# A change to a kernel

A Trainium2 kernel in raw Bass. Each change is traced through the code before it is run; then its result is given, and at the end why.

## The inputs

The reference program's inputs, by name, type and shape:

~~~text
x: float32 [6250, 256]
src: int32 [100000]
dst: int32 [100000]
L0_gnn_W: float32 [256, 256]
L0_gnn_bias: float32 [256]
L0_mix_Wqkv: float32 [256, 768]
L0_mix_Wproj: float32 [256, 256]
L0_mix_bproj: float32 [256]
L0_mix_ln_g: float32 [256]
L0_mix_ln_b: float32 [256]
L0_mix_Wg1: float32 [256, 64]
L0_mix_bg1: float32 [64]
L0_mix_Wg2: float32 [64, 256]
L0_mix_bg2: float32 [256]
L0_ffn_attention_mask: float32 [8, 1, 1, 512]
L0_ffn_wr: float32 [256, 1]
L0_ffn_br: float32 [1]
L0_ffn_w1: float32 [256, 1024]
L0_ffn_b1: float32 [1024]
L0_ffn_w2: float32 [1024, 256]
L0_ffn_b2: float32 [256]
~~~

## The kernel

This version passes the check below. Parts that the changes do not touch are left out, as marked.

~~~python
import struct
from contextlib import ExitStack
import concourse.bass as bass
from concourse import mybir
F32 = mybir.dt.float32
BF16 = mybir.dt.bfloat16
I32 = mybir.dt.int32
ALU = mybir.AluOpType
ACT = mybir.ActivationFunctionType
AX = mybir.AxisListType
NODES, C, EDGES = 6250, 256, 100000
P = 125
NW = NODES // P
NPAIR = NW // 2
EP, EC = 125, EDGES // 125
GH = C // 4
HID = 4 * C
HC = HID // 128
KEEP = NODES // 2 - 1
EPS = 1e-5
TILE = 128
# ... lines 22 to 31 stand in the diff
NHIST = EC // HCH
RUN = 4
COLBITS, ROWBITS = 13, 7
NOROW, NOWIN, BASE = 127, 63, 0x20000000
# ... lines 36 to 53 stand in the diff
EARLY = 768
KT_BANK = (4, 5)
EARLY_LOG = 8
SPRAY = 112
SPILL = 4
def gps_layer(nc, x, src, dst, W, bias, Wqkv, Wproj, bproj, ln_g, ln_b, Wg1, bg1, Wg2, bg2,
              wr, br, w1, b1, w2, b2, out):
    table = nc.dram_tensor("table", (NODES, PART), BF16, kind="Internal").ap()
    ctx = ExitStack()
    with ctx:
        def sb(name, shape, dt=F32):
            return ctx.enter_context(nc.sbuf_tensor(name, shape, dt))
        def sem(name):
            return ctx.enter_context(nc.semaphore(name))
        bank = [ctx.enter_context(nc.psum_tensor(f"bank{i}", [128, 512], F32)) for i in range(8)]
# ... lines 69 to 84 left out
        onehot_g = onehot[:, :, :].rearrange("p (g u) r -> p g (u r)", u=GROUP)
        gath_g = gath[:, :, :].rearrange("p (g u) c -> p g (u c)", u=GROUP)
# ... lines 87 to 95 left out
        part_f = sb("part_f", [128, 1])
# ... lines 97 to 99 left out
        ident = sb("ident", [128, 128])
# ... lines 101 to 103 left out
        ones = sb("ones", [128, 256])
        zeros_b = sb("zeros_b", [128, 264], BF16)
        zeros = zeros_b[:, :].bitcast(F32)
# ... lines 107 to 110 left out
        proj = sb("proj", [128, 2, C])
        Wg1_in = sb("Wg1_in", [128, 2, GH])
        Wg1_g = sb("Wg1_g", [128, 2, GH])
        Wg2_b = sb("Wg2_b", [GH + 1, C])
        w1_sb = sb("w1_sb", [128, 2, HID])
        w2_sb = sb("w2_sb", [128, HC, C])
        lng = sb("lng", [128, 2])
# ... lines 118 to 124 stand in the diff
        br_bc = sb("br_bc", [P, 1])
        bn = sb("bn", [P, 2, 6])
        mean_n = sb("mean_n", [P, NW])
        var = sb("var", [P, NW])
        rstd = sb("rstd", [P, NW])
        nmr = sb("nmr", [P, NW])
# ... lines 131 to 133 left out
        nwt = sb("nwt", [P, 3, NW])
        cnt = spent_all[:, 0 * NW:1 * NW]
        til = spent_all[:, 1 * NW:2 * NW]
        til_i = spent_all[:, 2 * NW:3 * NW].bitcast(I32)
        pad = spent_all[:, 3 * NW:4 * NW]
        pad_i = spent_all[:, 4 * NW:5 * NW].bitcast(I32)
        fill = spent_all[:, 6 * NW:7 * NW]
        scan = spent_all[:, 5 * NW:6 * NW]
        group_end = sb("group_end", [1, NW + 2], I32)
# ... lines 143 to 152 stand in the diff
        row_f = sb("row_f", [1, C])
        ones_b = sb("ones_b", [65, 128], BF16)
        rows_b = sb("rows_b", [65, C], BF16)
        rows_h = sb("rows_h", [65, C], BF16)
        row_part = sb("row_part", [1, C], BF16)
        ek = xn
        vv_all = sb("vv", [128, 2, 2, 129])
        vv = vv_all[0:P, :, :, :]
# ... lines 161 to 167 stand in the diff
        wz1 = sb("wz1", [P, 1])
        x1 = keyA[0:P, 1 * C:2 * C]
        z = keyA[0:P, 2 * C:3 * C]
        zw = keyA[0:P, 3 * C:4 * C]
        zT = vv_all[:, :, :, :].rearrange("p a b n -> p (a b n)")[:, 0:2 * P].rearrange("p (c n) -> p c n", c=2)
        hid = keyB[:, 0:HC * P].rearrange("p (k n) -> p k n", k=HC)
# ... lines 174 to 180 left out
        mask = spent[:, 4 * NW:7 * NW].rearrange("p (a w) -> p a w", a=3)
        scr = spent[:, 11 * NW:(11 + LEVELS) * NW].rearrange("p (a w) -> p a w", a=LEVELS)
        csum = sb("csum", [P, LEVELS])
        eqsum = sb("eqsum", [P, 1])
        thr = sb("thr", [P, 2])
        want = sb("want", [P, 2])
# ... lines 187 to 203 stand in the diff
        held = [of[:, :, :].rearrange("p a c -> p (a c)") for of in (w1_sb, w2_sb)]
        def turned_x(m, ahead=1):
            n = ahead * 2 * P
            if m < HELD:
                flat = held[m // 8][:, m % 8 * 2 * P:m % 8 * 2 * P + n]
                return flat.rearrange("p (w c n) -> p w c n", w=ahead, c=2)
            return xnT[:, m:m + ahead, :, :]
        x_v = x.rearrange("(p w) c -> p w c", w=NW)
# ... lines 212 to 217 stand in the diff
            for lo, hi in halves:
                sp.dma_start(e_int[lo:hi, :], src_v[lo:hi, :]).then_inc(s["edges"], 16)
            for lo, hi in halves:
                sp.dma_start(col_of[lo:hi, 0:EC], dst_v[lo:hi, :]).then_inc(s["edges"], 16)
            for q in range(NXL):
                for lo, hi in halves:
                    sp.dma_start(big_g[lo:hi, q * XCH:(q + 1) * XCH, :],
                                 x_v[lo:hi, q * XCH:(q + 1) * XCH, :]).then_inc(s_x[q], 16)
            late = [
                (proj[:, :, :], Wproj.rearrange("(c p) n -> p c n", p=128)),
                (bproj_bc[:, :], bproj.rearrange("(a n) -> a n", a=1).to_broadcast([P, C])),
                (b2_bc[:, :], b2.rearrange("(a n) -> a n", a=1).to_broadcast([P, C])),
                (wr_bc[:, :], wr.rearrange("n a -> a n").to_broadcast([P, C])),
                (br_bc[:, :], br.rearrange("(a n) -> a n", a=1).to_broadcast([P, 1])),
            ]
            for to, of in late:
                sp.dma_start(to, of).then_inc(s["wload"], 16)
            with nc.allow_non_contiguous_dma(reason="a short vector onto partitions"):
                sp.dma_start(b1_sb[:, :], b1.rearrange("(c p) -> p c", p=128)).then_inc(s["wload"], 16)
            sp.wait_ge(s["hist"], NHIST + 1)
            sp.wait_ge(s["xstore"], HELD)
            for n in range(2):
                sp.dma_start(big_t[:, n * 8:(n + 1) * 8, 0:2 * P],
                             held[n][:, 0:8 * 2 * P].rearrange("p (w c) -> p w c", w=8)).then_inc(s["moved"], 16)
            sp.wait_ge(s["moved"], 32)
# ... lines 243 to 257 stand in the diff
            def indices(i, part):
                lo, hi = IDX_PARTS[part]
                sp.dma_start(idx_stage[:, lo * GROUP:hi * GROUP],
                             col_of[:, bass.ds(i * NB + lo * GROUP, (hi - lo) * GROUP)]).then_inc(s_idx[part], 16)
            def landed(i, k):
                for j in range(k * GROUP, (k + 1) * GROUP):
                    sp.wait_ge(s_slot[j], i * 16 + 16)
                sp.sem_inc(s["arrived"], 1)
            for part in range(len(IDX_PARTS)):
                indices(0, part)
            with sp.Fori(0, rounds - 1) as i:
                for part, (lo, hi) in enumerate(IDX_PARTS):
                    for k in range(lo, hi):
                        landed(i, k)
                    indices(i + 1, part)
            for k in range(ROUND):
                landed(rounds - 1, k)
            for g in range(NW // OUTW):
                sp.wait_ge(s["final"], (g + 1) * OUTW)
                sp.dma_start(out_v[0:SPRAY, g * OUTW:(g + 1) * OUTW, :],
                             big_g[0:SPRAY, g * OUTW:(g + 1) * OUTW, :]).then_inc(s["outs"], 16)
            sp.wait_ge(s["outs"], 2 * 16 * (NW // OUTW))
        @block.gpsimd
        def _(g):
            g.iota(iota_i[:, :], pattern=[[1, 128]], base=0, channel_multiplier=0).then_inc(s["const"], 1)
            g.iota(part_i[:, :], pattern=[[0, 1]], base=0, channel_multiplier=1).then_inc(s["const"], 1)
            g.memset(ident[:, :], 0.0).then_inc(s["const"], 1)
            g.memset(ones[:, :], 1.0).then_inc(s["const"], 1)
            g.memset(zeros[:, :], 0.0).then_inc(s["const"], 1)
            g.memset(vv_all[:, :, :, 128:129], 1.0).then_inc(s["const"], 1)
            g.wait_ge(s["const"], 6)
            g.affine_select(out=ident[:, :], in_=ident[:, :], compare_op=ALU.not_equal, fill=1.0, base=0,
                            pattern=[[-1, 128]], channel_multiplier=1).then_inc(s["const2"], 1)
            g.affine_select(out=lower[:, :], in_=ones[:, 0:128], compare_op=ALU.is_gt, fill=0.0, base=0,
                            pattern=[[1, 128]], channel_multiplier=-1).then_inc(s["const2"], 1)
            g.affine_select(out=heads[:, :], in_=ones[:, 0:128], compare_op=ALU.is_ge, fill=0.0, base=0,
                            pattern=[[-32, 4], [0, 32]], channel_multiplier=1).then_inc(s["const2"], 1)
            g.wait_ge(s["const2"], 3)
# ... lines 296 to 329 stand in the diff
                        for j in range(k * GROUP, (k + 1) * GROUP):
                            g.indirect_dma_start(
                                out=gath[:, j, :], out_offset=None, in_=table[:, :],
                                in_offset=bass.IndirectOffsetOnAxis(ap=idx_stage[:, j:j + 1],
# ... lines 334 to 340 stand in the diff
                (qkv[:, :, :], Wqkv.rearrange("(c p) n -> p c n", p=128)),
                (Wg1_in[:, :, :], Wg1.rearrange("(c p) n -> p c n", p=128)),
# ... lines 343 to 355 stand in the diff
                if w % XCH == 0:
                    a.wait_ge(s_x[w // XCH], 32)
                if w >= SPILL:
                    a.wait_ge(s["bn"], w - SPILL + 1)
                a.activation(unused(xn)[:, w % SPILL, :], big_g[0:P, w, :], ACT.Identity, scale=-1.0 / C,
                             accum_out=mean_n[:, w:w + 1]).then_inc(s["bn"], 1)
            for w in range(NW):
                a.wait_ge(s["bn"], w + 1)
                if w >= SPILL:
                    a.wait_ge(s["bna"], w - SPILL + 1)
                a.activation(unused(h_s)[:, w % SPILL, :], big_g[0:P, w, :], ACT.Square, bias=mean_n[:, w:w + 1],
                             accum_out=var[:, w:w + 1]).then_inc(s["bna"], 1)
            a.wait_ge(s["wmain"], 16 * 9)
            for c in range(2):
                a.activation(Wg1_g[:, c, :], Wg1_in[:, c, :], ACT.Identity, scale=lng[:, c:c + 1]).then_inc(s["wev"], 1)
            a.wait_ge(s["wtp"], 1)
            a.activation(WT[:, :, :], bank[0][:, :].rearrange("p (c n) -> p c n", c=2), ACT.Copy).then_inc(s["wev"], 1)
            a.activation(WqT[:, :, :], bank[1][:, :].rearrange("p (c n) -> p c n", c=2), ACT.Copy).then_inc(s["wev"], 1)
            a.wait_ge(s["stats"], 1)
            def scaled(m):
                if m >= 2:
                    a.wait_ge(s["tp"], m - 1)
                a.activation(xn[:, m % 2, :], big_g[0:P, m, :], ACT.Identity, bias=nmr[:, m:m + 1],
                             scale=rstd[:, m:m + 1]).then_inc(s["xn"], 1)
            def stored(m):
                a.wait_ge(s["tp"], m + 1)
                if m == HELD:
                    a.wait_ge(s["hist"], NHIST + 1)
                a.activation(turned_x(m)[:, 0, :, :], bank[m % 2][:, 0:2 * P].rearrange("p (c n) -> p c n", c=2),
                             ACT.Copy).then_inc(s["xstore"], 1)
            def hidden_out(m):
                j = m % 2
                a.wait_ge(s["hid"], m + 1)
# ... lines 389 to 426 stand in the diff
                if m >= 2:
                    a.wait_ge(s["ctxp"], m - 1)
                a.activation(ek[:, j, :], bank[4 + j][0:P, 0:C], ACT.Exp).then_inc(s["ekv"], 1)
                a.activation(vv[:, j, :, 0:128], bank[4 + j][0:P, C:2 * C].rearrange("p (h n) -> p h n", h=2),
                             ACT.Copy).then_inc(s["ekv"], 1)
            a.wait_ge(s["normd"], 1)
# ... lines 433 to 447 stand in the diff
                a.wait_ge(s["xm"], m + 1)
                a.dma_start(xt[:, j, :], x_v[:, bass.ds(m, 1), :].rearrange("p a c -> p (a c)")).then_inc(s_xt[j], 16)
            def hidden(m):
                a.wait_ge(s["ztp"], m + 2)
                a.activation(zT[:, :, :], bank[4][:, 0:2 * P].rearrange("p (c n) -> p c n", c=2),
                             ACT.Copy).then_inc(s["zT"], 1)
                for k in range(HC):
# ... lines 455 to 457 left out
                    a.activation(hid[:, k, :], bank[5 + k // 4][:, (k % 4) * P:(k % 4 + 1) * P], ACT.Gelu_apprx_tanh,
                                 bias=b1_sb[:, k:k + 1]).then_inc(s["gelu"], 1)
            def window(w, j, first=False, last=False):
                if not last:
                    loads(w + 1, 1 - j)
                if not first:
# ... lines 464 to 470 stand in the diff
                window(i * 2 + 2, 0)
            window(NW - 1, 1, last=True)
            hidden(NW - 1)
            for g in range(NW // OUTW):
                a.wait_ge(s["final"], (g + 1) * OUTW)
                a.dma_start(out_v[SPRAY:P, g * OUTW:(g + 1) * OUTW, :],
                            big_g[SPRAY:P, g * OUTW:(g + 1) * OUTW, :]).then_inc(s["outs"], 16)
        @block.tensor
        def _(t):
            for n, free in (("selfused", 2), ("used", ROUND), ("op", 1), ("pp", 1), ("ztp", 1), ("yp", 1)):
                t.sem_inc(s[n], free)
            t.wait_ge(s["const2"], 5)
            t.matmul(bank[3][:, 0:NW], ident_b[:, :], zeros_b[:, 0:NW], start=True, stop=False, skip_group_check=True)
            def histogram(n):
                t.wait_ge(s["hotr"], n + 1)
# ... lines 486 to 488 left out
                last.then_inc(s["hist"], 1)
            histogram(0)
            t.wait_ge(s["wmain"], 16 * 9)
            for c in range(2):
                for o in range(2):
                    t.transpose(bank[0][:, c * C + o * 128:c * C + (o + 1) * 128],
                                W_in[:, o, c * 128:(c + 1) * 128], ident[:, :])
            for c in range(2):
                for o in range(2):
# ... lines 498 to 506 stand in the diff
            def turn(m):
                t.wait_ge(s["xn"], m + 1)
                if m >= 2:
                    t.wait_ge(s["xstore"], m - 1)
                for c in range(2):
                    last = t.transpose(bank[m % 2][:, c * P:(c + 1) * P], xn[:, m % 2, c * 128:(c + 1) * 128], ident[0:P, 0:P])
                last.then_inc(s["tp"], 1)
            def hidden(m):
# ... lines 515 to 522 stand in the diff
                last.then_inc(s["hid"], 1)
            def keys(i):
                if i >= NB_KT:
                    t.wait_ge(s["kmaxd"], i - NB_KT + 1)
                for half in range(2):
                    for c in range(2):
                        last = t.matmul(bank[KT_BANK[i % NB_KT]][:, half * 2 * P:(half + 1) * 2 * P].rearrange("p (w n) -> p w n", w=2),
                                        qkv[:, c, C + half * 128:C + (half + 1) * 128], turned_x(2 * i, 2)[:, :, c, :],
# ... lines 531 to 540 stand in the diff
                    t.wait_ge(s["gate"], m)
                for half in range(2):
                    last = t.matmul(bank[6][:, half * P:(half + 1) * P], Wg2_b[:, half * 128:(half + 1) * 128], hgT[:, m % 2, :],
                                    start=True, stop=True)
                last.then_inc(s["gps"], 1)
            turn(0)
            for m in range(NW):
                if m in HIST_AT:
                    histogram(2 + HIST_AT.index(m))
                if m == HIST_AT[1]:
                    t.matmul(bank[3][:, 0:NW], ident_b[:, :], zeros_b[:, 0:NW], start=False, stop=True,
                             skip_group_check=True).then_inc(s["hist"], 1)
                if m == HIST_AT[1] + 2:
                    t.wait_ge(s["nwt"], 1)
# ... lines 555 to 571 stand in the diff
            def keys_values(m):
                j = m % 2
                if m >= 2:
                    t.wait_ge(s["ekv"], 2 * (m - 1))
                for c in range(2):
                    t.matmul(bank[4 + j][0:P, 0:C], xnT[:, m, c, :], qkv[:, c, C:2 * C], start=c == 0, stop=False)
# ... lines 578 to 588 left out
            t.wait_ge(s["xstore"], NW)
            t.wait_ge(s["moved"], 32)
            t.wait_ge(s["rowsh"], 1)
            main(0)
            main(1)
            t.wait_ge(s["kmaxd"], NPAIR + 1)
            for half in range(2):
                last = t.transpose(bank[3][0:1, C + half * 128:C + (half + 1) * 128], kmax[:, half:half + 1], ident[:, :])
            last.then_inc(s["kmt"], 1)
            t.wait_ge(s["gate"], NW)
            for half in range(2):
                t.matmul(bank[6 + half][:, 0:129], ident[:, :], zeros[:, 0:129], start=True, stop=False, skip_group_check=True)
            t.wait_ge(s["kmr"], 1)
            for m in range(NW):
                if m == KEYS_AT:
                    t.wait_ge(s["sortd"], 1)
                    for b in range(COLS // 128):
                        last = t.transpose(bank[2 + b // 4][:, (b % 4) * 128:(b % 4 + 1) * 128],
                                           sorted_keys[:, b * 128:(b + 1) * 128], ident[:, :])
                    last.then_inc(s["keyp"], 1)
# ... lines 609 to 611 left out
                for n in (2 * m + 2, 2 * m + 3):
                    if n < NW:
                        main(n)
            contexts(NW - 1)
            for half in range(2):
                last = t.matmul(bank[6 + half][:, 0:129], ident[:, :], zeros[:, 0:129], start=False, stop=True, skip_group_check=True)
            last.then_inc(s["ctxd"], 1)
            def sums(w, j, nth):
                first = t.value_load(group_end[0:1, bass.ds(w, 1)], min_val=0, max_val=MAXG - 1)
                end = t.value_load(group_end[0:1, bass.ds(w + 1, 1)], min_val=1, max_val=MAXG)
                t.wait_ge(s_hself[j], nth * 16 + 16)
                t.wait_ge(s["x1"], w + 1)
                t.matmul(bank[0][0:P, 0:2 * C], ident_b[0:P, 0:P], hself[:, j, 0:2 * C],
                         start=True, stop=False, skip_group_check=True)
                t.matmul(bank[0][0:P, 0:C], ident_b[0:P, 0:P], hself[:, j, 2 * C:3 * C],
                         start=False, stop=False, skip_group_check=True).then_inc(s["selfused"], 1)
                def group(q):
                    t.wait_ge(s["oh"], q + 1)
                    t.wait_ge(s["arrived"], q + (ROUND + 1))
                    slots, hot_slots = bass.ds(q % ROUND, 1), bass.ds(q % HOTS, 1)
                    for u in range(GROUP):
                        for lo, hi in ((2 * C, 3 * C), (0, 2 * C)):
                            last = t.matmul(bank[0][0:P, 0:hi - lo],
                                            onehot_g[:, hot_slots, u * 128:u * 128 + P].rearrange("p a r -> p (a r)"),
                                            gath_g[:, slots, u * PART + lo:u * PART + hi].rearrange("p a c -> p (a c)"),
                                            start=False, stop=False, skip_group_check=True)
                    last.then_inc(s["used"], 1)
                with t.Fori(first, end) as q:
# ... lines 640 to 644 left out
            def attention(m):
                t.wait_ge(s["og"], m + 1)
                for half in range(2):
                    for c in range(2):
                        last = t.matmul(bank[1][:, half * P:(half + 1) * P], Wqc[:, c, half * 128:(half + 1) * 128],
                                        xnT[:, bass.ds(m, 1), c, :].rearrange("p a n -> p (a n)"), start=c == 0, stop=c == 1)
# ... lines 651 to 657 left out
            def turn_z(m):
                t.wait_ge(s["zed"], m + 1)
                t.wait_ge(s["zT"], m + 1)
                for c in range(2):
                    last = t.transpose(bank[4][:, c * P:(c + 1) * P], z[:, c * 128:(c + 1) * 128], ident[0:P, 0:P])
                last.then_inc(s["ztp"], 1)
            def up(m):
                t.wait_ge(s["zT"], m + 2)
                t.wait_ge(s["gelu"], m * HC + 1)
                for k in range(HC):
                    for c in range(2):
                        last = t.matmul(bank[5 + k // 4][:, (k % 4) * P:(k % 4 + 1) * P],
                                        w1_sb[:, c, k * 128:(k + 1) * 128], zT[:, c, :], start=c == 0, stop=c == 1)
                    if k % 4 == 3:
                        last.then_inc(s["hp"], 1)
            def down(m):
                t.wait_ge(s["yv"], m + 1)
                for k in range(HC):
                    if k % 4 == 0:
                        t.wait_ge(s["gelu"], m * HC + (k + 5))
                    last = t.matmul(bank[7][0:P, 0:C], hid[:, k, :], w2_sb[:, k, :], start=k == 0, stop=k == HC - 1)
                last.then_inc(s["yp"], 1)
            def window(w, j, nth, first=False, last=False):
# ... lines 681 to 684 left out
                    attention(w + 1)
                if not first:
                    up(w - 1)
                if not first:
                    down(w - 1)
                if not last:
# ... lines 691 to 697 stand in the diff
                for half in range(2):
                    last = t.matmul(bank[4][:, c * C + half * 128:c * C + (half + 1) * 128],
                                    WqT[:, half, c * 128:(c + 1) * 128], ctxn[:, half, :], start=True, stop=True)
            last.then_inc(s["wqcp"], 1)
            t.wait_ge(s["wqcd"], 1)
            attention(0)
            project(0)
            window(0, 0, 0, first=True)
            with t.Fori(0, NPAIR - 1) as i:
                window(i * 2 + 1, 1, i)
                window(i * 2 + 2, 0, i + 1)
            window(NW - 1, 1, NPAIR - 1, last=True)
            for n in range(SEARCH):
                t.wait_ge(s["csum"], n + 1)
                t.matmul(bank[0][0:P, 0:LEVELS], ones[0:P, 0:P], csum[:, :], start=True, stop=True).then_inc(s["cntp"], 1)
            t.wait_ge(s["csum"], SEARCH + 1)
            t.matmul(bank[0][0:P, 0:1], ones[0:P, 0:P], csum[:, 0:1], start=True, stop=True)
            t.matmul(bank[1][0:P, 0:1], lower[0:P, 0:P], eqsum[:, :], start=True, stop=True).then_inc(s["cntp"], 1)
# ... lines 716 to 719 left out
        def _(v):
            made = [0]
            def step(ins):
                made[0] += 1
                ins.then_inc(s["chain"], 1)
                v.wait_ge(s["chain"], made[0])
            v.wait_ge(s["const"], 6)
            step(nc.vector.memset(hgT[GH:GH + 1, :, :], 1.0))
            step(nc.vector.tensor_copy(iota_f[:, :], iota_i[:, :]))
            step(nc.vector.tensor_copy(iota_b[:, :], iota_f[:, :]))
            step(nc.vector.tensor_copy(part_f[:, :], part_i[:, :]))
# ... lines 731 to 733 left out
            v.wait_ge(s["edges"], 64)
# ... lines 735 to 741 left out
            def histogram(n, between=None):
                if n:
                    v.wait_ge(s["hist"], n)
# ... lines 745 to 751 left out
                last.then_inc(s["hotr"], 1)
            def split_row(rows, made_of, ready):
                v.wait_ge(s[made_of], ready)
                for k in range(3):
                    step(nc.vector.tensor_copy(rows[32 * k:32 * k + 1, :], row_f[:, :]))
                    if k < 2:
                        step(nc.vector.tensor_copy(row_part[:, :], row_f[:, :]))
                        step(nc.vector.tensor_tensor(row_f[:, :], row_f[:, :], row_part[:, :], ALU.subtract))
# ... lines 760 to 776 left out
                    step(nc.vector.tensor_tensor(sign_t[:, m:m + 1], sign_t[:, m:m + 1], sign_i[:, m:m + 1], ALU.bitwise_xor))
            step(nc.vector.tensor_scalar(sign_t[:, :], sign_t[:, :], 1, None, ALU.bitwise_and))
            step(nc.vector.tensor_copy(sign[:, :], sign_t[:, :]))
            step(nc.vector.tensor_scalar(sign[:, :], sign[:, :], -2.0, 1.0, ALU.mult, ALU.add))
            step(nc.vector.memset(keyA[:, :], EMPTY))
            step(nc.vector.tensor_scalar(e_int, e_int, COLBITS + ROWBITS, BASE, ALU.logical_shift_left, ALU.bitwise_or))
# ... lines 783 to 794 stand in the diff
            def peek():
                n = peeks[0]
                v.wait_ge(s["kT"], n + 1)
                nc.vector.tensor_reduce(kpart[:, n, :], bank[KT_BANK[n % NB_KT]][:, 0:4 * P].rearrange("p (h n) -> p h n", h=2),
                                        AX.X, ALU.max).then_inc(s["kmaxd"], 1)
                peeks[0] += 1
            def exchange(lo_in, hi_in, lo_out, hi_out, quarters=4, open_keys=True):
                nc.vector.tensor_tensor(lo_out, lo_in, hi_in, ALU.min).then_inc(s["chain"], 1)
                nc.vector.tensor_tensor(hi_out, lo_in, hi_in, ALU.max).then_inc(s["chain"], 1)
                made[0] += 2
                v.wait_ge(s["chain"], made[0])
                cur.reverse()
                if open_keys:
                    before = stages[0]
                    stages[0] += quarters
                    if peeks[0] < NPAIR and stages[0] >= PEEK * (peeks[0] - PEEK_FROM) - PEEK_LEAD:
                        peek()
                        if peeks[0] == NPAIR:
                            v.wait_ge(s["kmaxd"], NPAIR)
                            nc.vector.tensor_reduce(kmax[:, :], kpart[:, :, :].rearrange("p i h -> p h i"), AX.X,
                                                    ALU.max).then_inc(s["kmaxd"], 1)
                    if before < KMAX_AT <= stages[0]:
                        split_row(rows_b, "kmx", 1)
                        v.sem_inc(s["kmr"], 1)
# ... lines 819 to 826 left out
            def local_stage(k, e, lo, hi, open_keys=True):
                size = 1 << k
                a, b = (q[:, lo:hi] for q in cur)
                if e == k - 1:
                    a, b = (q.rearrange("p (n s) -> p n s", s=size) for q in (a, b))
                    back = a[:, :, size - 1:size // 2 - 1:-1] if size > 2 else a[:, :, 1:2]
                    exchange(a[:, :, 0:size // 2], back, b[:, :, 0:size // 2], b[:, :, size // 2:size],
                             (hi - lo) // 256, open_keys)
                else:
                    a, b = (q.rearrange("p (n two d) -> p n two d", two=2, d=1 << e) for q in (a, b))
                    exchange(a[:, :, 0, :], a[:, :, 1, :], b[:, :, 0, :], b[:, :, 1, :], (hi - lo) // 256, open_keys)
            local = [(k, e) for k in range(1, LOGF + 1) for e in range(k - 1, -1, -1)]
            early = [(k, e) for k, e in local if k <= EARLY_LOG]
            step(nc.vector.tensor_scalar(keyA[:, 0:EARLY], keyA[:, 0:EARLY], sign[:, 0:1], None, ALU.mult))
            def lead(lo, hi):
# ... lines 842 to 847 stand in the diff
            step(nc.vector.tensor_scalar(nwt[:, 0, :], var[:, :], EPS, None, ALU.add))
            inverse_sqrt(rstd[:, :], nwt[:, 0, :], nwt[:, 1, :])
            step(nc.vector.tensor_tensor(nmr[:, :], mean_n[:, :], rstd[:, :], ALU.mult))
            step(nc.vector.tensor_tensor(nwt[:, 0, :], var[:, :], rstd[:, :], ALU.mult))
            step(nc.vector.tensor_tensor(nwt[:, 0, :], nwt[:, 0, :], rstd[:, :], ALU.mult))
            step(nc.vector.tensor_scalar(nwt[:, 0, :], nwt[:, 0, :], EPS, None, ALU.add))
            inverse_sqrt(r2[:, :], nwt[:, 0, :], nwt[:, 1, :])
            v.sem_inc(s["stats"], 1)
# ... lines 856 to 858 left out
            split_row(rows_h, "wmain", 16 * 9)
            v.sem_inc(s["rowsh"], 1)
# ... lines 861 to 866 left out
            v.wait_ge(s["hist"], NHIST + 1)
            nc.vector.tensor_copy(deg[:, :], bank[3][0:P, 0:NW]).then_inc(s["nwt"], 1)
            v.wait_ge(s["nwt"], 1)
            step(nc.vector.tensor_scalar(nwt[:, 0, :], deg[:, :], 1.0, None, ALU.add))
            inverse_sqrt(norm[:, :], nwt[:, 0, :], nwt[:, 1, :])
            v.sem_inc(s["normd"], 1)
            v.wait_ge(s["cntp"], 1)
# ... lines 874 to 877 left out
            step(nc.vector.scalar_tensor_tensor(pad[:, :], til[:, :], float(GEDGE), cnt[:, :], ALU.mult, ALU.subtract))
            step(nc.vector.tensor_scalar(cnt[:, :], iota_f[:, 0:NW], -float(NOWIN), None, ALU.add))
            for k in range(GROUP):
                step(nc.vector.tensor_scalar(fill[:, :], pad[:, :], -float(TILE * k), part_f[:, :], ALU.add, ALU.is_gt))
# ... lines 882 to 886 left out
            step(nc.vector.tensor_tensor_scan(scan[:, :], ones[:, 0:NW], til[:, :], 0.0, ALU.mult, ALU.add))
            step(nc.vector.memset(group_end[:, 0:1], 0))
            step(nc.vector.tensor_copy(group_end[:, 1:NW], scan[0:1, 0:NW - 1]))
            step(nc.vector.tensor_scalar(group_end[:, NW + 1:NW + 2], scan[0:1, NW - 1:NW], 1.0 / ROUND,
                                         (ROUND - 1.0) / ROUND - 0.5 + 0.5 / ROUND, ALU.mult, ALU.add))
            step(nc.vector.tensor_scalar(group_end[:, NW:NW + 1], group_end[:, NW + 1:NW + 2], float(ROUND), None, ALU.mult))
# ... lines 893 to 918 left out
            assert peeks[0] == NPAIR and stages[0] > KMAX_AT
            assert cur[0] is sorted_keys
            v.sem_inc(s["sortd"], 1)
            v.wait_ge(s["keyp"], 1)
# ... lines 923 to 926 left out
            nc.vector.tensor_scalar(col_of[:, :].rearrange("q (p b) -> q b p", b=8), keys_i, (1 << COLBITS) - 1, None,
                                    ALU.bitwise_and).then_inc(s["tabs"], 1)
            step(nc.vector.tensor_scalar(cur[0][:, :].bitcast(I32).rearrange("q (b p) -> q b p", b=8), keys_i, COLBITS,
                                         (1 << ROWBITS) - 1, ALU.logical_shift_right, ALU.bitwise_and))
            nc.vector.tensor_copy(row_of[:, :].rearrange("q (p b) -> q b p", b=8),
                                  cur[0][:, :].bitcast(I32).rearrange("q (b p) -> q b p", b=8)).then_inc(s["tabs"], 1)
            v.wait_ge(s["tabs"], 2)
            for n in ("x1", "og", "yv"):
                v.sem_inc(s[n], 1)
            v.sem_inc(s["xm"], 2)
            def hots(m):
                first = v.value_load(group_end[0:1, bass.ds(m, 1)], min_val=0, max_val=MAXG - 1)
                end = v.value_load(group_end[0:1, bass.ds(m + 1, 1)], min_val=1, max_val=MAXG)
                with v.Fori(first, end) as q:
                    v.wait_ge(s["used"], q + (ROUND - HOTS + 1))
                    slots = bass.ds(q % HOTS, 1)
                    for u in range(GROUP):
                        last = nc.vector.tensor_scalar(
                            onehot_g[:, slots, u * 128:u * 128 + P].rearrange("p a r -> p (a r)"),
                            iota_b[:, 0:P], row_of[:, bass.ds(q * GROUP + u, 1)], None, ALU.is_equal)
                    last.then_inc(s["oh"], 1)
            def base_of(m):
                return big_g[0:P, bass.ds(m, 1), :].rearrange("p a c -> p (a c)")
            def gated(m):
                v.wait_ge(s["op"], m + 2)
                v.wait_ge(s["pp"], m + 1)
                nc.vector.scalar_tensor_tensor(ogT[:, :, :], big_g[:, bass.ds(m, 1), 0:2 * P].rearrange("p a (c n) -> p (a c) n", c=2),
# ... lines 954 to 961 left out
            def normed(w):
                wi = bass.ds(w, 1)
# ... lines 964 to 968 left out
                v.sem_inc(s["issued"], 1)
# ... lines 970 to 972 left out
                nc.vector.bn_stats(bn[:, 0, :], x1[:, :]).then_inc(s["st"], 1)
                v.wait_ge(s["st"], w * 2 + 1)
                v.sem_inc(s["issued"], 1)
                nc.vector.bn_aggr(mv2[:, :], bn[:, 0, :]).then_inc(s["st"], 1)
# ... lines 977 to 990 left out
                nc.vector.tensor_scalar(z[:, :], x1[:, :], mv2[:, 0:1], root, ALU.subtract, ALU.mult).then_inc(s["zed"], 1)
# ... lines 992 to 997 left out
            def fed(m):
                v.wait_ge(s["yp"], m + 2)
                nc.vector.tensor_tensor(y_all[:, bass.ds(m, 1), :].rearrange("p a c -> p (a c)"), bank[7][0:P, 0:C],
# ... lines 1001 to 1012 left out
            v.wait_ge(s["wload"], 16 * 8)
# ... lines 1014 to 1028 left out
            with v.Fori(0, NPAIR - 1) as i:
                window(i * 2 + 1, 1, i + 1)
                window(i * 2 + 2, 0, i + 1)
            window(NW - 1, 1, NPAIR, last=True)
# ... lines 1033 to 1045 left out
            for part in range(2):
# ... lines 1047 to 1052 left out
                for bit in range(DIGIT * ((TOP_STEPS, LOW_STEPS)[part] - 1), -1, -DIGIT):
                    step(nc.vector.tensor_scalar(tmp1[:, :], iota_f[0:P, 1:LEVELS + 1], float(1 << bit), thr[:, part:part + 1],
                                                 ALU.mult, ALU.add))
                    step(nc.vector.tensor_tensor(scr[:, :, :], half_k[:, part:part + 1, :].to_broadcast([P, LEVELS, NW]),
                                                 tmp1[:, :].rearrange("p (a n) -> p a n", n=1).to_broadcast([P, LEVELS, NW]),
# ... lines 1058 to 1060 left out
                    v.wait_ge(s["cntp"], 1 + counts)
# ... lines 1062 to 1068 left out
            step(nc.vector.tensor_tensor_scan(mask[:, 2, :], ones[0:P, 0:NW], mask[:, 1, :], 0.0, ALU.mult, ALU.add))
            v.wait_ge(s["cntp"], SEARCH + 2)
            step(nc.vector.tensor_scalar(tmp1[:, 0:1], bank[0][0:P, 0:1], -1.0, float(KEEP), ALU.mult, ALU.add))
            step(nc.vector.tensor_scalar(tmp1[:, 1:2], bank[1][0:P, 0:1], tmp1[:, 0:1], -1.0, ALU.subtract, ALU.mult))
# ... lines 1073 to 1076 left out
            for w in range(NW):
# ... lines 1078 to 1080 left out
                nc.vector.scalar_tensor_tensor(big_g[0:P, w, :], y_all[:, w, :], coef[:, w:w + 1], big_g[0:P, w, :],
                                               ALU.mult, ALU.add).then_inc(s["final"], 1)
# ... lines 1083 to 1100 left out
~~~

## The check

Each version is built for the chip and then run in the instruction-level simulator with its race detector on. The run must end, and the outputs must be finite and agree with the reference within bounds. A version can fail by a data race, a semaphore race, a deadlock, NaN or inf, wrong values, a read of memory that it has not written, or a refusal by the build. The simulator fills memory that was never written with NaN and refuses most reads of bytes that still belong to an earlier tile.

## Change 1, to the kernel above

~~~diff
--- before.py
+++ after.py
@@ -22,10 +22,10 @@
 COLS = 1024
 LOGF = 10
 NB = 20
-GROUP = 4
+GROUP = 2
 GEDGE = GROUP * TILE
 ROUND = NB // GROUP
-HOTS = 4
+HOTS = 8
 NOH = HOTS * GROUP
 MAXG = COLS // GROUP
 HCH = 200
@@ -36,18 +36,19 @@
 EMPTY = struct.unpack("<f", struct.pack("<I", BASE | NOWIN << COLBITS + ROWBITS | NOROW << COLBITS))[0]
 PART = 3 * C
 NEWTON = 3
+NPARTS = 3
 DIGIT = 3
 LEVELS = (1 << DIGIT) - 1
 LOW = 17
 TOP_STEPS, LOW_STEPS = 5, 6
 SEARCH = TOP_STEPS + LOW_STEPS
-IDX_PARTS = ((0, 2), (2, ROUND))
+IDX_PARTS = ((0, 4), (4, ROUND))
 NB_KT = 2
 PEEK_FROM, PEEK, PEEK_LEAD = 7, 17, 12
 KMAX_AT = PEEK * (NPAIR - 1 - PEEK_FROM) + 8
 HELD = 16
 HIST_AT = (6, 14)
-KEYS_AT = 40
+KEYS_AT = 42
 LEADS = (4, 9, 16)
 XCH = 10
 NXL = NW // XCH
@@ -118,7 +119,7 @@
         lnb = sb("lnb", [128, 2])
         lnb_wide = sb("lnb_wide", [128, 2, 128])
         b1_sb = sb("b1_sb", [128, HC])
-        bg1_bc = sb("bg1_bc", [P, GH])
+        bg1_t = sb("bg1_t", [GH, 1])
         bproj_bc = sb("bproj_bc", [P, C])
         b2_bc = sb("b2_bc", [P, C])
         wr_bc = sb("wr_bc", [P, C])
@@ -143,10 +144,8 @@
         xn = sb("xn", [P, 2, C])
         h_s = sb("h_s", [P, 2, C])
         h_res = sb("h_res", [P, 2, C])
-        parts = sb("parts", [P, 2, 3, C], BF16)
+        parts = sb("parts", [P, NPARTS, 3, C], BF16)
         hg = sb("hg", [P, 2, GH])
-        hgb = sb("hgb", [P, 2, GH])
-        hact = sb("hact", [P, 2, GH])
         hgT = sb("hgT", [GH + 1, 2, P])
         kmax = sb("kmax", [128, 2])
         kpart = sb("kpart", [128, NPAIR, 2])
@@ -161,7 +160,7 @@
         rden = sb("rden", [128, 2])
         ctxn = lnb_wide
         xt = h_s
-        hself = parts[:, :, :, :].rearrange("p j a c -> p j (a c)")
+        hself = parts[:, 0:2, :, :].rearrange("p j a c -> p j (a c)")
         ogT = W_in[:, 1, 0:2 * P].rearrange("p (c n) -> p c n", c=2)
         xb = W_in[0:P, 0, :]
         xm = keyA[0:P, 0 * C:1 * C]
@@ -187,17 +186,19 @@
         tmp1 = nwt[:, 0, 0:LEVELS]
         above = nwt[:, 1, 0:LEVELS + 1]
         coef = spent[:, 10 * NW:11 * NW]
-        names = ("edges wload wmain const const2 wprep wtp wev hotr hist stats normd rowsh nwt bn bna bg1 kps cntp chain sortd "
-                 "keyp tabs tabfree final issued outs xn tp hid main hgv hgb hact gtp ghT gps gate hev split hout xstore "
+        names = ("edges wload wmain const const2 wtp wev hotr hist stats normd rowsh nwt bn bna bg1 kps cntp chain sortd "
+                 "keyp tabs final issued outs xn tp hid main hgv gtp ghT gps gate hev mid split hout xstore "
                  "moved kT kmaxd cntd kmt kmx kmr kv ekv ctxp ctxd ctxn wqcp wqcd oh arrived used selfused "
                  "op og pp xb xm sum xh x1 st nt zed zwt ztp zT hp gelu yp yv base csum").split()
         s = {n: sem("s_" + n) for n in names}
         s_slot = [sem(f"s_slot{j}") for j in range(NB)]
         s_hself = [sem(f"s_hself{j}") for j in range(2)]
         s_xt = [sem(f"s_xt{j}") for j in range(2)]
-        s_tab = [sem(f"s_tab{j}") for j in range(2)]
+        s_tab = [sem(f"s_tab{j}") for j in range(NPARTS)]
         s_idx = [sem(f"s_idx{j}") for j in range(len(IDX_PARTS))]
         s_x = [sem(f"s_in{j}") for j in range(NXL)]
+        def tab_landed(m, n):
+            return 32 * len(range(n, m, NPARTS))
         block = ctx.enter_context(nc.Block())
         src_v = src.rearrange("(p j) -> p j", p=EP)
         dst_v = dst.rearrange("(p j) -> p j", p=EP)
@@ -212,6 +213,7 @@
         out_v = out.rearrange("(p w) c -> p w c", w=NW)
         tab_v = table.rearrange("(p w) c -> p w c", w=NW)
         OUTW = 5
+        row_parts = ((0, SPRAY), (SPRAY, P))
         @block.sync
         def _(sp):
             halves = ((0, SPRAY), (SPRAY, P))
@@ -243,15 +245,11 @@
             sp.wait_ge(s["kT"], HELD // 2)
             sp.dma_start(w1_sb[:, :, :], w1.rearrange("(c p) n -> p c n", p=128)).then_inc(s["wload"], 16)
             sp.dma_start(w2_sb[:, :, :], w2.rearrange("(c p) n -> p c n", p=128)).then_inc(s["wload"], 16)
-            sp.sem_inc(s["tabfree"], 2)
-            with sp.Fori(0, NPAIR) as i:
-                for j in range(2):
-                    sp.wait_ge(s["split"], i * 2 + (j + 3))
-                    sp.dma_start(tab_v[:, bass.ds(i * 2 + j, 1), :].rearrange("p a c -> p (a c)"),
-                                 parts[:, j, :, :].rearrange("p a c -> p (a c)")).then_inc(s_tab[j], 16)
-                for j in range(2):
-                    sp.wait_ge(s_tab[j], i * 16 + 16)
-                    sp.sem_inc(s["tabfree"], 1)
+            for m in range(NW):
+                n = m % NPARTS
+                sp.wait_ge(s["split"], m + 1)
+                for lo, hi in row_parts:
+                    sp.dma_start(tab_v[lo:hi, m, :], parts[lo:hi, n, :, :].rearrange("p a c -> p (a c)")).then_inc(s_tab[n], 16)
             sp.wait_ge(s["tabs"], 2)
             sp.sem_inc(s["arrived"], ROUND)
             rounds = sp.value_load(group_end[0:1, NW + 1:NW + 2], min_val=1, max_val=COLS // NB)
@@ -296,34 +294,22 @@
             g.affine_select(out=heads[:, :], in_=heads[:, :], compare_op=ALU.is_ge, fill=0.0, base=31,
                             pattern=[[32, 4], [0, 32]], channel_multiplier=-1).then_inc(s["const2"], 1)
             g.tensor_copy(ident_b[:, :], ident[:, :]).then_inc(s["const2"], 1)
-            g.sem_inc(s["split"], 2)
-            g.wait_ge(s["bg1"], 1)
-            with g.Fori(0, NPAIR) as i:
-                for j in range(2):
-                    g.wait_ge(s["hgv"], i * 2 + (j + 1))
-                    g.sem_inc(s["issued"], 1)
-                    g.tensor_tensor(hgb[:, j, :], hg[:, j, :], bg1_bc[:, :], ALU.add).then_inc(s["hgb"], 1)
-            with g.Fori(0, NPAIR) as i:
-                for j in range(2):
-                    w = i * 2 + j
-                    g.wait_ge(s["hev"], w + 3)
-                    g.sem_inc(s["issued"], 1)
-                    g.tensor_tensor(h_res[:, j, :], h_s[:, j, :], parts[:, j, 0, :], ALU.subtract).then_inc(s["hout"], 1)
-                    g.wait_ge(s["hout"], w * 2 + 1)
-                    g.sem_inc(s["issued"], 1)
-                    g.tensor_copy(parts[:, j, 1, :], h_res[:, j, :]).then_inc(s["hout"], 1)
-                    g.wait_ge(s["hout"], w * 2 + 2)
-                    g.sem_inc(s["issued"], 1)
-                    g.tensor_tensor(parts[:, j, 2, :], h_res[:, j, :], parts[:, j, 1, :], ALU.subtract).then_inc(s["split"], 1)
-            for j in range(2):
-                g.wait_ge(s_tab[j], 16 * NPAIR)
+            for m in range(NW):
+                j, n = m % 2, m % NPARTS
+                g.wait_ge(s["hev"], m + 1)
+                g.tensor_tensor(h_res[:, j, :], h_s[:, j, :], parts[:, n, 0, :], ALU.subtract).then_inc(s["hout"], 1)
+                g.wait_ge(s["mid"], m + 1)
+                g.wait_ge(s["hout"], m + 1)
+                g.tensor_tensor(parts[:, n, 2, :], h_res[:, j, :], parts[:, n, 1, :], ALU.subtract).then_inc(s["split"], 1)
+            for n in range(NPARTS):
+                g.wait_ge(s_tab[n], tab_landed(NW, n))
             g.wait_ge(s["tabs"], 2)
             rounds = g.value_load(group_end[0:1, NW + 1:NW + 2], min_val=1, max_val=COLS // NB)
             with g.Fori(0, rounds) as i:
                 for part, (lo, hi) in enumerate(IDX_PARTS):
                     g.wait_ge(s_idx[part], i * 16 + 16)
                     for k in range(lo, hi):
-                        if k == ROUND - 1:
+                        if k == ROUND - 4 // GROUP:
                             g.wait_ge(s["ctxd"], 1)
                         g.wait_ge(s["used"], i * ROUND + (k + 1))
                         g.sem_inc(s["issued"], 1)
@@ -334,7 +320,7 @@
                                                                     axis=0)).then_inc(s_slot[j], 16)
         @block.scalar
         def _(a):
-            for n, free in (("hev", 2), ("zT", 1), ("gelu", 1)):
+            for n, free in (("zT", 1), ("gelu", 1)):
                 a.sem_inc(s[n], free)
             first = [
                 (W_in[:, :, :], W.rearrange("(o p) i -> p o i", p=128)),
@@ -343,13 +329,13 @@
                 (Wg2_b[0:GH, :], Wg2),
                 (Wg2_b[GH:GH + 1, :], bg2.rearrange("(a n) -> a n", a=1)),
                 (row_f[:, :], bias.rearrange("(a n) -> a n", a=1)),
-                (bg1_bc[:, :], bg1.rearrange("(a n) -> a n", a=1).to_broadcast([P, GH])),
             ]
             for to, of in first:
                 a.dma_start(to, of).then_inc(s["wmain"], 16)
             with nc.allow_non_contiguous_dma(reason="two short vectors onto partitions"):
                 a.dma_start(lng[:, :], ln_g.rearrange("(c p) -> p c", p=128)).then_inc(s["wmain"], 16)
                 a.dma_start(lnb[:, :], ln_b.rearrange("(c p) -> p c", p=128)).then_inc(s["wmain"], 16)
+                a.dma_start(bg1_t[:, :], bg1.rearrange("(p a) -> p a", a=1)).then_inc(s["wmain"], 16)
             def unused(of):
                 return of[:, :, :].rearrange("p a c -> p (a c)").bitcast(BF16).rearrange("p (a c) -> p a c", a=SPILL)
             for w in range(NW):
@@ -389,38 +375,41 @@
                 a.activation(hg[:, j, :], bank[2][0:P, 0:GH], ACT.Identity,
                              scale=r2[:, m:m + 1]).then_inc(s["hgv"], 1)
             def activated(m):
-                a.wait_ge(s["hgb"], m + 1)
-                a.activation(hact[:, m % 2, :], hgb[:, m % 2, :], ACT.Gelu).then_inc(s["hact"], 1)
-            def gate_turned(m):
                 a.wait_ge(s["gtp"], m + 1)
-                a.activation(hgT[0:GH, m % 2, :], bank[7][0:GH, 0:P], ACT.Copy).then_inc(s["ghT"], 1)
+                a.activation(hgT[0:GH, m % 2, :], bank[7][0:GH, 0:P], ACT.Gelu, bias=bg1_t[:, :]).then_inc(s["ghT"], 1)
             def gate_out(m):
                 a.wait_ge(s["gps"], m + 1)
                 a.activation(big_g[:, m, 0:2 * P], bank[6][:, 0:2 * P], ACT.Tanh, scale=0.5).then_inc(s["gate"], 1)
             scaled(0)
             scaled(1)
             stored(0)
+            a.wait_ge(s["bg1"], 1)
             for m in range(NW):
                 if m + 1 < NW:
                     stored(m + 1)
+                if m:
+                    activated(m - 1)
                 hidden_out(m)
-                if m:
-                    gate_turned(m - 1)
                 if m + 2 < NW:
                     scaled(m + 2)
-                activated(m)
                 if m:
                     gate_out(m - 1)
-            gate_turned(NW - 1)
+            activated(NW - 1)
             gate_out(NW - 1)
             def h_out(m):
                 j = m % 2
+                n = m % NPARTS
                 a.wait_ge(s["main"], m + 1)
-                a.wait_ge(s["split"], m + 1)
-                a.wait_ge(s["tabfree"], m + 1)
+                if m >= 2:
+                    a.wait_ge(s["split"], m - 1)
+                if m >= NPARTS:
+                    a.wait_ge(s_tab[n], tab_landed(m, n))
                 a.activation(h_s[:, j, :], bank[j][0:P, 0:C], ACT.Identity, scale=norm[:, m:m + 1])
-                a.activation(parts[:, j, 0, :], bank[j][0:P, 0:C], ACT.Identity,
+                a.activation(parts[:, n, 0, :], bank[j][0:P, 0:C], ACT.Identity,
                              scale=norm[:, m:m + 1]).then_inc(s["hev"], 1)
+            def middle(m):
+                a.wait_ge(s["hout"], m + 1)
+                a.activation(parts[:, m % NPARTS, 1, :], h_res[:, m % 2, :], ACT.Copy).then_inc(s["mid"], 1)
             def exponents(m):
                 j = m % 2
                 a.wait_ge(s["kv"], m + 1)
@@ -433,15 +422,18 @@
             h_out(0)
             a.wait_ge(s["kmt"], 1)
             a.activation(row_f[:, :], bank[3][0:1, C:2 * C], ACT.Copy, scale=-1.0).then_inc(s["kmx"], 1)
-            a.activation(hact[:, 0, 0:1], hgb[:, 0, 0:1], ACT.Exp)
+            a.activation(hg[:, 0, 0:1], part_f[0:P, :], ACT.Exp)
             h_out(1)
+            middle(0)
             for m in range(NW):
                 exponents(m)
                 for n in (2 * m + 2, 2 * m + 3):
                     if n < NW:
                         h_out(n)
-            for j in range(2):
-                a.wait_ge(s_tab[j], 16 * NPAIR)
+                    if n <= NW:
+                        middle(n - 1)
+            for n in range(NPARTS):
+                a.wait_ge(s_tab[n], tab_landed(NW, n))
             def loads(m, j):
                 a.wait_ge(s["selfused"], m + 1)
                 a.dma_start(hself[:, j, :], tab_v[:, bass.ds(m, 1), :].rearrange("p a c -> p (a c)")).then_inc(s_hself[j], 16)
@@ -464,7 +456,7 @@
                     hidden(w - 1)
             loads(0, 0)
             a.wait_ge(s["wload"], 16 * 8)
-            a.activation(hact[:, 0, 0:1], hgb[:, 0, 0:1], ACT.Gelu_apprx_tanh)
+            a.activation(hg[:, 0, 0:1], part_f[0:P, :], ACT.Gelu_apprx_tanh)
             window(0, 0, first=True)
             with a.Fori(0, NPAIR - 1) as i:
                 window(i * 2 + 1, 1)
@@ -498,9 +490,8 @@
                     last = t.transpose(bank[1][:, c * C + o * 128:c * C + (o + 1) * 128],
                                        qkv[:, o, c * 128:(c + 1) * 128], ident[:, :])
             last.then_inc(s["wtp"], 1)
-            t.wait_ge(s["wprep"], 1)
             for c in range(2):
-                last = t.matmul(bank[6][0:P, 0:GH], lnb_wide[:, c, 0:P], Wg1_in[:, c, :], start=c == 0, stop=c == 1)
+                last = t.matmul(bank[6][0:GH, 0:1], Wg1_in[:, c, :], lnb[:, c:c + 1], start=c == 0, stop=c == 1)
             last.then_inc(s["kps"], 1)
             histogram(1)
             t.wait_ge(s["wev"], 4)
@@ -515,8 +506,6 @@
                 t.wait_ge(s["xstore"], m + 1)
                 if m:
                     t.wait_ge(s["hgv"], m)
-                else:
-                    t.wait_ge(s["bg1"], 1)
                 for c in range(2):
                     last = t.matmul(bank[2][0:P, 0:GH], turned_x(m)[:, 0, c, :], Wg1_g[:, c, :],
                                     start=c == 0, stop=c == 1)
@@ -531,10 +520,10 @@
                                         start=c == 0, stop=c == 1)
                 last.then_inc(s["kT"], 1)
             def turn_gate(m):
-                t.wait_ge(s["hact"], m + 1)
+                t.wait_ge(s["hgv"], m + 1)
                 if m:
                     t.wait_ge(s["ghT"], m)
-                t.transpose(bank[7][0:GH, 0:P], hact[:, m % 2, :], ident[0:P, 0:P]).then_inc(s["gtp"], 1)
+                t.transpose(bank[7][0:GH, 0:P], hg[:, m % 2, :], ident[0:P, 0:P]).then_inc(s["gtp"], 1)
             def gate(m):
                 t.wait_ge(s["ghT"], m + 1)
                 if m:
@@ -555,17 +544,19 @@
                     t.matmul(bank[3][:, 64:64 + NW], ones[0:P, 0:128], deg[:, :], start=True, stop=True).then_inc(s["cntp"], 1)
                 if m + 1 < NW:
                     turn(m + 1)
+                if m:
+                    turn_gate(m - 1)
                 hidden(m)
                 if m % 2:
                     keys(m // 2)
                 if m:
-                    turn_gate(m - 1)
                     gate(m - 1)
             turn_gate(NW - 1)
             gate(NW - 1)
             def main(m):
                 j = m % 2
-                t.wait_ge(s["hev"], m + 1)
+                if m >= 2:
+                    t.wait_ge(s["hev"], m - 1)
                 for c in range(2):
                     t.matmul(bank[j][0:P, 0:C], xnT[:, m, c, :], WT[:, c, :], start=c == 0, stop=False)
                 t.matmul(bank[j][0:P, 0:C], ones_b[:, 0:P], rows_h[:, :], start=False, stop=True).then_inc(s["main"], 1)
@@ -691,7 +682,7 @@
                     project(w + 1)
             t.wait_ge(s["wload"], 16 * 8)
             t.wait_ge(s["tabs"], 2)
-            t.wait_ge(s["hev"], NW + 2)
+            t.wait_ge(s["hev"], NW)
             sums(0, 0, 0)
             t.wait_ge(s["ctxn"], 1)
             for c in range(2):
@@ -783,12 +774,6 @@
             step(nc.vector.tensor_scalar(row_i, row_i, COLBITS, None, ALU.logical_shift_left))
             step(nc.vector.tensor_tensor(e_int, e_int, row_i, ALU.bitwise_or))
             step(nc.vector.tensor_tensor(keyA[0:EP, 0:EC].bitcast(I32), e_int, col_of[0:EP, 0:EC], ALU.bitwise_or))
-            v.wait_ge(s["wmain"], 16 * 9)
-            for c in range(2):
-                last = nc.vector.tensor_scalar(lnb_wide[:, c, :], ones[:, 0:128], lnb[:, c:c + 1], None, ALU.mult)
-            last.then_inc(s["wprep"], 1)
-            v.wait_ge(s["kps"], 1)
-            nc.vector.tensor_tensor(bg1_bc[:, :], bank[6][0:P, 0:GH], bg1_bc[:, :], ALU.add).then_inc(s["bg1"], 1)
             cur = [keyA, keyB]
             stages = [0]
             peeks = [0]
@@ -842,6 +827,8 @@
                 for k, e in early[lo:hi]:
                     local_stage(k, e, 0, EARLY, open_keys=False)
             histogram(1)
+            v.wait_ge(s["kps"], 1)
+            nc.vector.tensor_tensor(bg1_t[:, :], bank[6][0:GH, 0:1], bg1_t[:, :], ALU.add).then_inc(s["bg1"], 1)
             lead(0, LEADS[0])
             v.wait_ge(s["bna"], NW)
             step(nc.vector.tensor_scalar(var[:, :], var[:, :], 1.0 / C, None, ALU.mult))
~~~

### Trace

1. The diff in order.
- Constants: `GROUP` 4→2, so `ROUND` 5→10 and `MAXG` 256→512. `HOTS` 4→8 keeps `NOH` at 16. `IDX_PARTS` is re-cut, `NPARTS = 3` is added, `KEYS_AT` goes 40→42.
- `bg1_bc` becomes `bg1_t` [64, 1]. `hgb` and `hact` go. `parts` gets 3 slots and `hself` views the first two.
- Names: `wprep`, `tabfree`, `hgb`, `hact` go and `mid` comes. `s_tab` has 3 entries.
- SP: table stores unrolled, two DMAs per tile. GpSimd: the bias loop is gone, the split is unrolled, the middle part moves to ACT, and the `ctxd` guard moves.
- ACT: bias inside the Gelu, `middle`, new waits in `h_out`, new warm-up operands. PE: a bias matmul in [GH, 1], `turn_gate` earlier, `main` waits shifted. DVE: `lnb_wide` build removed, bias add moved after `histogram(1)`.

2. Group arithmetic. Slots per round stay at 20: `onehot_g` has 8 groups of 2, `gath_g` 10 groups of 2. `IDX_PARTS` times `GROUP` gives columns 0–8 and 8–20, as before. The `ctxd` guard was at k=4 with 4 slots each, so slot 16; now k = 10 − 2 = 8 with 2 each, again slot 16.

3. Do the ring waits follow? `used` starts at 10. DVE group q overwrites hot slot q%8, last read by group q−8; its completion brings `used` to 10+(q−8)+1 = q+3, and the code waits `q + (ROUND - HOTS + 1)` = q+3. GpSimd waits i*10+k+1 = q+1, which is the end of group q−10. PE waits `arrived` at q+11 after SP's initial 10. All three agree.

4. Is the rounded group count right? `group_end[NW+1]` is s/10 + 0.9 − 0.5 + 0.05 = s/10 + 0.45. s=10 gives 1.45→1, s=11 gives 1.55→2, s=1 gives 0.55→1. That is the ceiling under nearest rounding, the form the expression is built for. Padding is at most 255 per window, so about 112750 slots or 441 groups, under 51 rounds of 10 = 510, inside `MAXG` 512. Padding `fill` runs k over 0 and 1, covering pads up to 256. The lines forming `til` (874–877) and placing fill (882–886) are left out.

5. DMA loads on `wmain`. The `first` list drops from 7 to 6, and the block of short vectors rises from 2 to 3: still 9, matching every `16 * 9`. `bg1_t` is [64, 1] from `(p a) -> p a`, inside the non-contiguous permission.

6. The bias matmul: stationary `Wg1_in[:, c, :]` is [128, 64], moving `lnb[:, c:c+1]` is [128, 1], output `bank[6][0:GH, 0:1]` is 64×1. That is Wg1ᵀ·ln_b, the old row turned into a column. PE already waited `wmain` 144 before the transposes, so the removed `wprep` wait guarded only `lnb_wide`, which this matmul no longer reads. `lnb_wide` survives as `ctxn`; its writer is in left-out lines, and PE reads it after `s["ctxn"]`.

7. DVE lost its own `wmain` wait, yet it reads `bg1_t`. Is the DMA ordered first? PE's `kps` increment comes from a matmul behind PE's wait on all nine loads, and DVE waits `kps`. `split_row(rows_h, "wmain", 16 * 9)` still has its own wait for `row_f`. The add has one PSUM input and one SBUF input, both starting at partition 0, which is legal.

8. Can moving the add after `histogram(1)` block? PE issues `kps` before its `histogram(1)`, and DVE emits the hots for `histogram(1)` before waiting `kps`. DVE's histogram needs `hist` ≥ 1 from PE's `histogram(0)`, earlier in PE's stream. ACT waits `bg1` only after `stats`, which DVE raises later than `bg1`. No cycle forms. Bank 6 is next written by `gate(0)` behind `ghT` 1, which ACT raises after `bg1`, so DVE's read comes first.

9. Gate loop, m=0: ACT does `stored(1)`, `hidden_out(0)`, `scaled(2)`; PE does `turn(1)`, `hidden(0)`. m=1: PE `turn(2)` has `xn` 3; `turn_gate(0)` needs `hgv` 1, raised; `hidden(1)` needs `hgv` 1 and `xstore` 2; `gate(0)` needs `ghT` 1. ACT `stored(2)`, then `activated(0)` needs `gtp` 1, raised before `hidden(1)`; then `hidden_out(1)`, `scaled(3)`, `gate_out(0)`. m=25 repeats with `turn_gate(24)` on `hgv` 25 and `ghT` 24. The tail: `turn_gate(49)` needs `hgv` 50, `gate(49)` needs `ghT` 50, and ACT finishes `activated(49)`, `gate_out(49)`.

10. Reuse inside that loop. `hg[m%2]` is rewritten by `hidden_out(m)` after `hid` m+1, which PE raises behind `turn_gate(m-1)`, so slot m−2 was read. `hgT[m%2]` is rewritten by `activated(m)` after `gtp` m+1, behind `gate(m-2)` on PE. The Trainium skill's TensorE page says matmuls complete in program order, so those increments cover the earlier reads. Bank 7 is guarded by `ghT` m.

11. The Gelu: input `bank[7][0:64, 0:125]`, bias `bg1_t` per partition, output `hgT[0:64]`. The scale `r2` was applied per node before the turn and the bias per feature after it: the same sum. Row `GH` keeps DVE's ones.

12. Split, first trips. `h_out(0)`, `h_out(1)` raise `hev` 1, 2. GpSimd subtracts tile 0, `hout` 1; `middle(0)` waits `hout` 1, writes `parts[0,1]`, `mid` 1; GpSimd writes `parts[0,2]`, `split` 1. SP stores tile 0. ACT at m=0: `h_out(2)` wants `split` 1, available; `middle(1)` wants `hout` 2, available from `hev` 2; `h_out(3)` wants `split` 2 and `s_tab[0]` ≥ `tab_landed(3,0)` = 32, tile 0's two DMAs; `middle(2)` follows.
At m=24 n=50 runs only `middle(49)`. Every `middle` from 0 to 49 occurs once, after its `h_out`.

13. Slot hazards. `h_s[j]` is rewritten after `split` m−1, meaning tile m−2 was subtracted. `h_res[j]` is rewritten by GpSimd after `hev` m+1, behind that same `split`, whose final subtract waited `mid`. That covers ACT's read and all eight Q7 cores, satisfying the GPSIMD warning on consecutive Pool instructions. `parts[n]` is rewritten only after both DMAs of tile m−3 land.

14. Shared `s_tab` increments: the DMA page warns of two in-flight transfers filling each other's count. Here the waits take the full 32 per tile, and tile m+3 cannot be issued before `h_out(m+3)` saw it. Ends: counts 17, 17, 16 give 544, 544, 512, matching `tab_landed(50, n)`. Then `hself` (slots 0, 1) and `xt` are loaded by ACT after those waits.

15. PE `main(m)`: `hev` lost its +2, so m+1 becomes m−1, and `NW + 2` becomes `NW`. `main(0)` and `main(1)` run after `xstore` 50, so banks 0 and 1 are drained. `keys_values` does not depend on the split.

16. Warm-ups read `part_f[0:P, :]`, written by a DVE `step` long before `stats`, and write `hg[:, 0, 0:1]` after `gtp` 50: ordered. `KEYS_AT` 42 exceeds m=23, where the mains end, and ACT has consumed bank 3's row before `kmr`.

17. Space: `parts` adds 1536 bytes, removals return about 1280. The total cannot be formed from the printed lines. No printed line still uses a deleted name.

18. Weighing: no fault appears. The riskiest new access is ACT's `middle` writing `parts[:, n, 1, :]` between two GpSimd steps; `g.wait_ge(s["mid"], m + 1)` and the `s_tab` wait in `h_out` close it. The remaining doubt lies in the left-out uses of `GROUP` and in the SBUF total. The forecast is a pass.

Verdict before the run: it passes the check (chance of passing: 87 in 100).

### Result

The version produced NaN or inf.

~~~text
NonfiniteError: dt.float32@part_f_set:[[1, 125], [1, 1]]_acted has 36 nonfinite elements, 28.799999999999997%
~~~

## Trying a fix

The message names a ScalarE read of `part_f` over 125 partitions and one column, with 36 nonfinite results, 28.8 percent. The changed warm-up `a.activation(hg[:, 0, 0:1], part_f[0:P, :], ACT.Exp)` is that read. `part_f` is copied from `part_i`, an iota with `channel_multiplier=1`, so it holds 0 to 124. Exp exceeds the float32 range above about 88.7, so partitions 89 to 124 overflow: exactly 36 of 125. Step 16 checked only the order of this read, not its values. The former operand was a column of `hgb`. A repair can give the warm-up an initialised, bounded operand. `ones[0:P, 0:1]` holds 1.0 and stays constant for the later search. The `Gelu_apprx_tanh` warm-up takes the same large indices; it gets the same operand, although the message does not accuse it.

~~~diff
--- before.py
+++ after.py
@@ -423,5 +423,5 @@
             a.wait_ge(s["kmt"], 1)
             a.activation(row_f[:, :], bank[3][0:1, C:2 * C], ACT.Copy, scale=-1.0).then_inc(s["kmx"], 1)
-            a.activation(hg[:, 0, 0:1], part_f[0:P, :], ACT.Exp)
+            a.activation(hg[:, 0, 0:1], ones[0:P, 0:1], ACT.Exp)
             h_out(1)
             middle(0)
@@ -457,5 +457,5 @@
             loads(0, 0)
             a.wait_ge(s["wload"], 16 * 8)
-            a.activation(hg[:, 0, 0:1], part_f[0:P, :], ACT.Gelu_apprx_tanh)
+            a.activation(hg[:, 0, 0:1], ones[0:P, 0:1], ACT.Gelu_apprx_tanh)
             window(0, 0, first=True)
             with a.Fori(0, NPAIR - 1) as i:
~~~

Exp of 1.0 is finite on all 125 partitions, and so is the Gelu. GpSimd writes `ones` before `const` reaches 6, DVE waits for that count, and ACT waits for DVE's `stats`, so the reads are ordered. No count or allocation changes. The run stopped before the later Exp, gathers and search could be judged, so a race or wrong value there may still be hidden; the traced waits make a pass likely. Chance of passing: 85 in 100.

The patched version passed the check.

The run confirms that the nonfinite result is gone and that nothing behind it fails the check; the patched version was not run on a chip. The patch cures the fault: the Exp now takes 1.0 instead of an index, with no wait added and no part of the change given up. The `Gelu_apprx_tanh` line was not run alone, so its need is unproven.

## Why change 1 failed

The deciding rule comes from the message: the simulator refuses a nonfinite activation result, even one written to scratch. Before the change the line read `hgb[:, 0, 0:1]`, gate pre-activation values on which that Exp stayed finite in the passing run.

A chip's outputs would not suffer by the printed code: `hg` slot 0 is last read by `turn_gate(48)`, ahead of the `gtp` 50 that ACT has awaited, and no later printed line reads it.

The trace in hindsight. Step 16 went wrong where it closed with "ordered". It tested who writes the operand and when. It assumed that a result nobody uses may hold any value, and never put the operand's values through the function, although the check statement lists nonfinite values as a failure.

Step 18's "no fault appears" and its forecast of a pass are therefore false. It ranked `middle` as the riskiest new access, although the changed operand of a fast-growing function had not been evaluated. The counts hold on a recount: 112750 slots are 440.4 groups, so 441 is a safe upper figure, with nine `wmain` loads, 544, 544 and 512 on `s_tab`, and 1536 bytes added to `parts` against 1280 removed.

Step 15's "`keys_values` does not depend on the split" holds only for its direct waits: it waits `ekv`, which ACT raises behind the `split` waits of `h_out`. The patched version's pass shows that this closes no cycle.

To carry over. When a change gives a throwaway activation a new input, work out that input's range and check that the function stays finite over all of it, its ends included: an Exp of an fp32 index overflows from 89 on, and this simulator rejects an inf activation result even in unread scratch.
